# Attention pipeline: placement of the next batch's turns, the last group's ones rows on GpSimd, and the order of turns and weighted sums on TensorE

A Trainium2 kernel in raw Bass, reviewed for correctness before it was run.

## The reference

~~~python
import numpy as np
import jax
import jax.numpy as jnp
def _softmax(x, axis=-1):
    return jax.nn.softmax(x, axis=axis)
def _gelu(x):
    return jax.nn.gelu(x, approximate=True)
def _silu(x):
    return jax.nn.silu(x)
def _sigmoid(x):
    return jax.nn.sigmoid(x)
def _layernorm(x, axis=-1, eps=1e-05):
    m = jnp.mean(x, axis=axis, keepdims=True)
    v = jnp.var(x, axis=axis, keepdims=True)
    return (x - m) / jnp.sqrt(v + eps)
def _scatter_add(tgt, idx, src, axis=0):
    return tgt.at[idx].add(src)
def _segment_sum(src, seg, n):
    return jax.ops.segment_sum(src, seg, n)
kernel_name = 'mk_adaln_d1_jaxref_r4_e501ff'
def setup_inputs(seed: int=0):
    np.random.seed(seed)
    _w = jnp.asarray
    def _L0_attn_setup():
        import jax, jax.numpy as jnp
        import numpy as np
        N_HEAD = 16
        key = jax.random.key(seed)
        k1, k2, k3 = jax.random.split(key, 3)
        B, T, C = (4, 512, 512)
        x = jax.random.normal(k1, (B, T, C), dtype=jnp.float32)
        W_attn = jax.random.normal(k2, (3 * C, C), dtype=jnp.float32) * 0.02
        W_proj = jax.random.normal(k3, (C, C), dtype=jnp.float32) * 0.02
        return {'x': x, 'W_attn': W_attn, 'W_proj': W_proj}
    _L0_attn_in = _L0_attn_setup()
    def _L0_ffn_setup():
        import jax, jax.numpy as jnp
        import numpy as np
        B, P = (32, 64)
        DIMS = [512, 1024, 1024, 512]
        key = jax.random.key(seed)
        ks = jax.random.split(key, 7)
        def lin(k, fan_out, fan_in):
            s = 1.0 / np.sqrt(fan_in)
            return jax.random.uniform(k, (fan_out, fan_in), jnp.float32, -s, s)
        return {'classifier_input': jax.random.normal(ks[0], (B, P, DIMS[0]), jnp.float32), 'W1': lin(ks[1], DIMS[1], DIMS[0]), 'b1': jax.random.uniform(ks[2], (DIMS[1],), jnp.float32, -0.02, 0.02), 'W2': lin(ks[3], DIMS[2], DIMS[1]), 'b2': jax.random.uniform(ks[4], (DIMS[2],), jnp.float32, -0.02, 0.02), 'W3': lin(ks[5], DIMS[3], DIMS[2]), 'b3': jax.random.uniform(ks[6], (DIMS[3],), jnp.float32, -0.02, 0.02)}
    _L0_ffn_in = _L0_ffn_setup()
    _L0_c = _w((lambda *s: np.random.randn(*s).astype(np.float32) * 0.05)(8, 512))
    _L0_wmod = _w((lambda *s: np.random.randn(*s).astype(np.float32) * 0.05)(512, 6 * 512) * 512 ** (-0.5))
    _d = {'L0_attn_x': _L0_attn_in['x'], 'L0_attn_W_attn': _L0_attn_in['W_attn'], 'L0_attn_W_proj': _L0_attn_in['W_proj'], 'L0_ffn_W1': _L0_ffn_in['W1'], 'L0_ffn_b1': _L0_ffn_in['b1'], 'L0_ffn_W2': _L0_ffn_in['W2'], 'L0_ffn_b2': _L0_ffn_in['b2'], 'L0_ffn_W3': _L0_ffn_in['W3'], 'L0_ffn_b3': _L0_ffn_in['b3'], 'L0_c': _L0_c, 'L0_wmod': _L0_wmod}
    _x0 = _d['L0_attn_x']
    _d['L0_attn_x'] = jax.random.normal(jax.random.fold_in(jax.random.key(seed), 1), (8, 512, 512), dtype=_x0.dtype)
    del _x0
    return _d
def reference(L0_attn_x, L0_attn_W_attn, L0_attn_W_proj, L0_ffn_W1, L0_ffn_b1, L0_ffn_W2, L0_ffn_b2, L0_ffn_W3, L0_ffn_b3, L0_c, L0_wmod):
    def _L0_attn_ref(x, W_attn, W_proj):
        import jax, jax.numpy as jnp
        import numpy as np
        N_HEAD = 16
        B, T, C = x.shape
        H = N_HEAD
        d = C // H
        qkv = jnp.einsum('btc,fc->btf', x, W_attn)
        q, k, v = jnp.split(qkv, 3, axis=-1)
        q = q.reshape(B, T, H, d).transpose(0, 2, 1, 3)
        k = k.reshape(B, T, H, d).transpose(0, 2, 1, 3)
        v = v.reshape(B, T, H, d).transpose(0, 2, 1, 3)
        att = jnp.einsum('bhqd,bhkd->bhqk', q, k)
        causal = jnp.tril(jnp.ones((T, T), dtype=bool))
        att = jnp.where(causal, att, -jnp.inf)
        att = jax.nn.softmax(att / jnp.sqrt(jnp.asarray(d, att.dtype)), axis=-1)
        out = jnp.einsum('bhqk,bhkd->bhqd', att, v)
        out = out.transpose(0, 2, 1, 3).reshape(B, T, C)
        return jnp.einsum('btc,oc->bto', out, W_proj)
    def _L0_ffn_ref(classifier_input, W1, b1, W2, b2, W3, b3):
        import jax, jax.numpy as jnp
        import numpy as np
        B, P = (32, 64)
        DIMS = [512, 1024, 1024, 512]
        x = classifier_input
        x = jax.nn.relu(jnp.einsum('bpd,hd->bph', x, W1) + b1)
        x = jax.nn.relu(jnp.einsum('bpd,hd->bph', x, W2) + b2)
        out = jnp.einsum('bpd,od->bpo', x, W3) + b3
        return out
    x = L0_attn_x
    mod = (_silu(L0_c) @ L0_wmod).reshape(L0_c.shape[0], 6, 1, -1)
    sa, ca, ga, sb, cb, gb = (mod[:, 0], mod[:, 1], mod[:, 2], mod[:, 3], mod[:, 4], mod[:, 5])
    ga = (2 * (ga >= 0) - 1) * jnp.maximum(jnp.abs(ga), 0.25)
    gb = (2 * (gb >= 0) - 1) * jnp.maximum(jnp.abs(gb), 0.25)
    h = _layernorm(x, axis=-1) * (1 + ca) + sa
    x = x + ga * _L0_attn_ref(h, L0_attn_W_attn, L0_attn_W_proj)
    h = _layernorm(x, axis=-1) * (1 + cb) + sb
    x = x + gb * _L0_ffn_ref(h, L0_ffn_W1, L0_ffn_b1, L0_ffn_W2, L0_ffn_b2, L0_ffn_W3, L0_ffn_b3)
    return x
_drawn_inputs = setup_inputs
def setup_inputs(seed=0):
    import zlib
    import numpy as np
    out = dict(_drawn_inputs(seed))
    spreads = {}
    factors = {'L0_attn_W_attn': 8.0,
     'L0_attn_W_proj': 8.0,
     'L0_ffn_W1': 10.56,
     'L0_ffn_b1': 64.0,
     'L0_ffn_b2': 64.0,
     'L0_ffn_b3': 63.723,
     'L0_ffn_W2': 2.973}
    for name, (base, spread) in spreads.items():
        noise = np.random.default_rng([zlib.crc32(name.encode()), seed]).standard_normal(out[name].shape)
        drawn = base * np.exp(spread * noise) if base else spread * noise
        out[name] = jnp.asarray(drawn.astype(out[name].dtype))
    for name, factor in factors.items():
        out[name] = (out[name] * factor).astype(out[name].dtype)
    return out
~~~

## The kernel before

This version passed the check below.

Parts that the change does not touch are left out, as marked.

~~~python
from contextlib import ExitStack
import concourse.bass as bass
from concourse import mybir
F32 = mybir.dt.float32
F32R = mybir.dt.float32r
F16 = mybir.dt.float16
BF16 = mybir.dt.bfloat16
ALU = mybir.AluOpType
ACT = mybir.ActivationFunctionType
AX = mybir.AxisListType
P = 128
B, T, C = 8, 512, 512
H, D = 16, 32
F = 1024
NC_ = C // P
NF = F // P
NT = T // P
PAIRS = H // 2
GROUPS = H // 4
UNITS = 5
SOFTMAX_SCALE = float(D) ** -0.5
P_SHIFT = 12 * 0.6931471805599453
MASKED = -1e30
EPS = 1e-5
GATE_FLOOR = 0.25
VW = 3 * D + 1
TERMS = ((0, 0), (0, 1), (1, 0))
# ... lines 28 to 32 left out
class Memory:
    def __init__(self, nc, ctx):
        self.nc, self.ctx = nc, ctx
    def sb(self, name, shape, dt=F32):
        return self.ctx.enter_context(self.nc.sbuf_tensor(name, shape, dt))
    def banks(self, name, n):
        return [self.ctx.enter_context(self.nc.psum_tensor(f"{name}{i}", [P, 512], F32)) for i in range(n)]
    def sem(self, name):
        return self.ctx.enter_context(self.nc.semaphore(name))
def build(nc, x, wqkv_t, wproj_t, w1_t, b1_c, w2_t, b2_c, w3_t, b3, c_t, wmod, attn_dram, gate_dram, y_dram,
          y2_dram, x2_dram, out):
    with ExitStack() as ctx:
        mem = Memory(nc, ctx)
        ident = mem.sb("ident", [P, P])
        mod_cols = mem.sb("mod_cols", [P, 2, 2 * NC_, B])
        layer_program(nc, mem, x, wqkv_t, c_t, wmod, ident, mod_cols, attn_dram, gate_dram, y_dram, y2_dram, x2_dram,
                      wproj_t, w1_t, w2_t, w3_t, b1_c, b2_c, b3, out)
SHIFT, SCALE, GATE = range(3)
MOD_LOADS = [(3 * s + j, j) for s in range(2) for j in (SHIFT, SCALE)] + [(3 * s + GATE, s) for s in range(2)]
W_BLOCK = 2 * P
W_ORDER = [0, C, 2 * C, W_BLOCK, C + W_BLOCK, 2 * C + W_BLOCK]
BY_QUERY = ((0, 0, 3, 0), (1, 0, 2, 0), (1, 0, 0, 384), (2, 1, 3, 0), (3, 1, 2, 0), (3, 1, 0, 384),
            (4, 0, 1, 0), (4, 1, 1, 256))
BY_KEY = ((0, 0, 0, 0), (1, 0, 3, 0), (1, 0, 1, 128), (2, 1, 0, 0), (3, 1, 3, 0), (3, 1, 1, 128),
          (4, 0, 2, 0), (4, 1, 2, 256))
LO_ON_POOL = (0, 1, 3, 4)
LO_ON_DVE = (2,)
def diagonals(bank, u, by_key):
    first = {t: col if by_key else col + P * t for u2, _, t, col in (BY_KEY if by_key else BY_QUERY) if u2 == u}
    if u in (0, 2):
        at = list(first.values())[0]
        return bank[:, at:at + P]
    if u == 4:
        at = 0 if by_key else P
        return bank[:].rearrange("p (h n) -> p h n", h=2)[:, :, at:at + P]
    at = min(first.values())
    return bank[:, at:at + 2 * P].rearrange("p (h n) -> p h n", h=2)
def mask_for(mask, u):
    return mask[:] if u in (0, 2) else mask[:].unsqueeze(1).broadcast_to([P, 2, P])
TURN, QK, V = "turn", "qk", "v"
def qk(f):
    return [(QK, f, c) for c in range(NC_)]
def values(g, t):
    return [(V, g, t, i) for i in range(2)]
NEXT_FROM = 4
SEQUENCE = [(TURN, c) for c in range(NC_)] + qk(0) + qk(1) + qk(2) + qk(3) + values(0, 0) + values(0, 1) \
    + values(0, 2) + qk(4) + values(0, 3) + qk(5) + qk(6) + qk(7) \
    + values(1, 0) + values(1, 1) + values(1, 2) + values(1, 3)
SECOND_STATS_AT = [(1, 0, 3), (1, 1, 0), (1, 1, 1), (1, 1, 3)]
SECOND_NORM_AT = [(1, 2, 3), (1, 3, 0), (1, 3, 1), (1, 3, 3)]
STATS_AT = [(2, 7, 1), (2, 7, 3), (1, 0, 1), (1, 0, 3)]
NORM_AT = [(1, 1, 1), (1, 1, 3), (1, 3, 1), (1, 3, 3)]
PER_SLOT = (4, 6, 6, 6, 6, 6, 7, 7)
TURN_AT = (2, 3, 3, 4)
CARRIED_AT = (0, 0, 1, 1)
SLOT_ORDER = [(NEXT_FROM + i) % PAIRS for i in range(PAIRS)]
WORK = {p: [[] for _ in range(UNITS)] for p in SLOT_ORDER}
for i, p in enumerate(SLOT_ORDER):
    for j in range(PER_SLOT[i]):
        WORK[p][j * UNITS // PER_SLOT[i] if i else TURN_AT[j]].append(SEQUENCE[sum(PER_SLOT[:i]) + j])
CARRIED = [[item for item, at in zip(SEQUENCE[sum(PER_SLOT):], CARRIED_AT) if at == u] for u in range(UNITS)]
assert sum(PER_SLOT) + len(CARRIED_AT) == len(SEQUENCE)
def last_item(item):
    return item[0] == TURN or item[-1] == (NC_ - 1 if item[0] == QK else 1)
def row_step(at, second, b, p, u):
    for ahead in (1, 2):
        n = b + ahead
        if n < B and (ahead, p, u) in (second if n == 1 else at):
            return n, (second if n == 1 else at).index((ahead, p, u))
    return None
def unit_of(item):
    return item if item[0] == TURN else item[:-1]
ORDER = [unit_of(i) for i in SEQUENCE if last_item(i)]
LIN = len(ORDER)
assert LIN % 2 == 0
def layer_program(nc, mem, x, wqkv_t, c_t, wmod, ident, mod_cols, attn_dram, gate_dram, y_dram, y2_dram, x2_dram,
                  wproj_t, w1_t, w2_t, w3_t, b1_c, b2_c, b3, out):
    mask_qk = mem.sb("mask_qk", [P, P], BF16)
    mask_kq = mem.sb("mask_kq", [P, P], BF16)
    ident_bf = mem.sb("ident_bf", [P, P], BF16)
    cc = mem.sb("c_sb", [P, NC_, B])
    silu = mem.sb("silu", [P, NC_, B])
    stats = mem.sb("bn_stats", [P, NT, 6])
    mean_var = mem.sb("mean_var", [P, NT, 2])
    var_eps = mem.sb("var_eps", [P, NT])
    rstd = mem.sb("rstd", [P, NT])
    minus_half = mem.sb("minus_half", [P, NT])
    mod_now = mem.sb("mod_now", [P, 2 * NC_])
    row_max = mem.sb("row_max", [P, 2, 2, NT])
    max_rows = mem.sb("max_rows", [2 * NT, 2, P], F32R)
    b1_cols = mem.sb("b1_cols", [P, NF])
    b2_cols = mem.sb("b2_cols", [P, NF])
    shift = mem.sb("mlp_shift", [P, NT])
    with ExitStack() as attention_ctx:
        amem = Memory(nc, attention_ctx)
        wqk = amem.sb("wqk", [P, 2, NC_, 2 * C], F32R)
# ... lines 129 to 132 left out
        full = amem.sb("full", [P, 2, T])
        stack = [amem.sb(f"stack{g}", [P, 2, 4, T], F32R) for g in range(GROUPS // 2)]
        with ExitStack() as raw_ctx:
            raw_mem = Memory(nc, raw_ctx)
# ... lines 137 to 156 left out
        o_bank, turn_bank = amem.banks("o_bank", 1)[0], amem.banks("turn", 1)[0]
    c_in, gates_out = mem.sem("c_in"), mem.sem("gates_out")
    raw_in = [mem.sem(f"raw_in{k}") for k in range(len(W_ORDER))]
    wm_in = [mem.sem(f"wm_in{j}") for j in range(2)]
    pool_step, exp_done, silu_step, mod_mm, mod_row, mod_turned, mod_taken, gate_row, gate_step, w_hi, w_lo = (
        mem.sem(n) for n in ("pool_step", "exp_done", "silu_step", "mod_mm", "mod_row", "mod_turned", "mod_taken",
                             "gate_row", "gate_step", "w_hi", "w_lo"))
    wm_gate_in = mem.sem("wm_gate_in")
# ... lines 165 to 167 left out
    lin_done, lin_act, lin_taken, h_low = (mem.sem(n) for n in ("lin_done", "lin_act", "lin_taken", "h_low"))
    v_mid_ready, v_split = (mem.sem(n) for n in ("v_mid_ready", "v_split"))
    stack_in = [mem.sem(f"stack_in{g}") for g in range(GROUPS)]
    first_stack_in = [mem.sem(f"first_stack_in{j}") for j in range(4)]
    score_done, score_taken, max_hi, turn_done, turn_taken = (
        mem.sem(n) for n in ("score_done", "score_taken", "max_hi", "turn_done", "turn_taken"))
    max_in = [mem.sem(f"max_in{p}") for p in range(PAIRS)]
    key_done, prob_ready, lo_dve, lo_pool, pv_done, o_taken, o_scaled, consts, ones_ready = (
        mem.sem(n) for n in ("key_done", "prob_ready", "lo_dve", "lo_pool", "pv_done", "o_taken", "o_scaled",
                             "consts", "ones_ready"))
    o_out = [mem.sem(f"o_out{g}") for g in range(2)]
    LIN_CREDITS, SCORE_CREDITS, KEY_CREDITS, PV_CREDITS, SCALED_CREDITS, V_CREDITS = 2, 2, 2, 4, 2, 2
    O_CREDITS = 1
    STACK_DMAS = 3 * 4
    MOD_STEPS, GATE_STEPS = 2, 8
    WARM_UP = 16
    V_UNITS = 2 * NT
# ... lines 185 to 203 left out
    def turn_bank_of(n, c):
        return score_bank[c - 2] if n == 0 and c >= 2 else lin_bank_of((TURN, c))
    def full_of(n, c):
        return o[:, c - 2].rearrange("p t n -> p (t n)") if n == 0 and c >= 2 else full[:, c % 2, :]
# ... lines 208 to 219 left out
    def rows_on_sync(b, p):
        return p == NEXT_FROM or b == B - 1 and NEXT_FROM < p <= PAIRS
    def store_unit(b, p):
        return 3 if b == B - 1 and p > NEXT_FROM else 1
    def max_rows_of(q, part):
        return f32(stack[q // 2][3 * D + part:3 * D + part + 1, 0, 2 * (q % 2):2 * (q % 2) + 2, :])
    def work(b, p, u, more):
        if p >= PAIRS:
            return []
        late = [(b, item) for item in CARRIED[u]] if p == NEXT_FROM else []
        if p >= NEXT_FROM and not more:
            return late
        return late + [(b + 1 if p >= NEXT_FROM else b, item) for item in WORK[p][u]]
    def work_before(b, p, u, more):
        if u:
            return work(b, p, u - 1, more)
        if p:
            return work(b, p - 1, UNITS - 1, more)
        if b:
            return work(b - 1, PAIRS - 1, UNITS - 1, True)
        return [(0, item) for item in before_first()]
    def before_first():
        return [item for p in range(NEXT_FROM, PAIRS) for step in WORK[p] for item in step]
    TAIL = 4
# ... lines 244 to 251 left out
    class Released:
        def query_key_weights(self, engine):
            engine.wait_ge(lin_done, lin_no(B - 1, (QK, 2 * GROUPS - 1)) + 1)
        def unit_reached(self, engine, p, u):
            if p < PAIRS:
# ... lines 257 to 263 left out
        def query_key_parts(self, engine):
            for g in range(GROUPS):
                engine.wait_ge(stack_in[g], 16 * STACK_DMAS * B)
        def value_rest(self, engine):
            engine.wait_ge(v_split, V_CREDITS + V_UNITS * B)
        def key_scores(self, engine, pair):
            engine.wait_ge(key_done, unit_no(B - 1, pair, UNITS))
        def low_probabilities(self, engine):
            engine.wait_ge(lo_dve, len(LO_ON_DVE) * (PAIRS * B + 1))
            engine.wait_ge(lo_pool, len(LO_ON_POOL) * (PAIRS * B + 1))
        def probabilities(self, engine):
            engine.wait_ge(pv_done, PV_CREDITS + H * B)
        def outputs(self, engine):
            for g in range(2):
                engine.wait_ge(o_out[g], 16 + 16 * B * GROUPS // 2)
        def batch_output(self, engine, k):
            for g in range(2):
                engine.wait_ge(o_out[g], 16 + 16 * (GROUPS // 2) * (k + 1))
        def score_banks(self, engine):
            engine.wait_ge(score_taken, SCORE_CREDITS + unit_no(B, 0, 0))
# ... lines 284 to 292 left out
    with nc.Block() as block:
        @block.sync
        def _(sp):
# ... lines 296 to 298 left out
            def load_stack(n, g):
# ... lines 300 to 306 left out
                if n == 0 and g == 3:
                    sp.wait_ge(gates_out, 16)
                for block_row in range(3):
                    for j in range(4):
# ... lines 311 to 326 left out
            for half in range(2):
                sp.wait_ge(mod_mm, half + 1)
                load_mod(sp, 2 + half)
            load_mod(sp, 4)
            for item in before_first():
                after_item(0, item)
            def slot(b, p, first, more):
                if first and p == 0:
                    wait_apart(sp, lin_done, lin_no(b, (TURN, NC_ - 1)) + 1, (o_out[0], 16))
                    load_x(b + 1)
                if p == NEXT_FROM + 1 and b + 2 < B:
                    wait_apart(sp, lin_done, lin_no(b + 1, (TURN, NC_ - 1)) + 1, (o_out[0], 16))
                    load_x(b + 2)
                for u in range(UNITS):
                    if first and (p, u) == (3, 0):
                        sp.wait_ge(gate_step, GATE_STEPS)
                        sp.dma_start(gate_dram.rearrange("b (g n) -> b g n", g=2), gates[:]).then_inc(gates_out, 16)
                    for n, item in work(b, p, u, more):
                        after_item(n, item)
                    done = behind(b, p, 4, first)
# ... lines 347 to 352 left out
                    if u == 2 and rows_on_sync(b, p):
                        n, q = behind(b, p, 1, first)
                        sp.wait_ge(turn_taken, 1 + PAIRS * n + q + 1)
                        for part in range(2):
                            sp.dma_start(max_rows_of(q, part), f32(max_rows[:, part, :])).then_inc(max_in[q], 16)
                    if not more:
                        early(p, u)
            early, mlp_rest = mlp_sync(sp)
# ... lines 361 to 363 left out
        def _(pool):
# ... lines 365 to 368 left out
            nc.gpsimd.memset(mask_kq[:], 0.0).then_inc(pool_step, 1)
            pool.wait_ge(consts, 1)
            pool.wait_ge(pool_step, 4)
            for m in (ident, ident_bf):
                nc.gpsimd.affine_select(out=m[:], in_=m[:], compare_op=ALU.not_equal, fill=1.0, base=0,
# ... lines 374 to 376 left out
            nc.gpsimd.affine_select(out=mask_kq[:], in_=mask_kq[:], compare_op=ALU.is_ge, fill=MASKED, base=0,
                                    pattern=[[1, P]], channel_multiplier=-1).then_inc(pool_step, 1)
            pool.sem_inc(lo_pool, len(LO_ON_POOL))
            pool.sem_inc(o_scaled, SCALED_CREDITS)
            def ones(g):
                pool.wait_ge(ones_ready, g + 1)
                nc.gpsimd.memset(f32(stack[g][3 * D:3 * D + 2, 1, :, :]), 1.0).then_inc(ones_ready, 1)
            def inverse_deviation(n):
                pool.wait_ge(var_ready, n + 1)
                nc.gpsimd.tensor_tensor(rstd[:], var_eps[:], minus_half[:], ALU.pow).then_inc(rstd_ready, 1)
            nc.gpsimd.memset(v[:, :, :, 3 * D:VW], 1.0).then_inc(ones_ready, 1)
            ones(0)
            pool.wait_ge(ones_ready, 2)
            inverse_deviation(0)
            def low_part(n, item):
                if item[0] == TURN:
                    c = item[1]
                    pool.wait_ge(lin_taken, LIN_CREDITS + lin_no(n, item) + 1)
                    nc.gpsimd.tensor_tensor(h[:, 1, c, :], full_of(n, c), f32(h[:, 0, c, :]), ALU.subtract)\
                        .then_inc(h_low, 1)
                if item[0] != V or not last_item(item):
                    return
                g, t = item[1:3]
                hs = slice(g * H // 2, (g + 1) * H // 2)
                rest = full[:, ORDER.index((V, g, t)) % 2, 0:C // 2].rearrange("p (h d) -> p h d", d=D)
                pool.wait_ge(v_mid_ready, v_no(n, g, t) + 1)
                nc.gpsimd.tensor_tensor(v[:, t, hs, 0:D], rest, v[:, t, hs, 2 * D:3 * D], ALU.subtract)\
                    .then_inc(v_split, 1)
            for item in before_first():
                low_part(0, item)
            pool.wait_ge(h_low, NC_)
            pool.wait_ge(v_split, V_CREDITS + sum(item[0] == V and last_item(item) for item in before_first()))
            ones(1)
            pool.wait_ge(ones_ready, 3)
            def values_until(p):
                return V_CREDITS + sum(item[0] == V and last_item(item)
                                       for item in before_first() + [i for q in range(p) for s in WORK[q] for i in s])
            def slot(b, p, first, more):
                if first and p == 1:
                    pool.wait_ge(w_lo, len(W_ORDER))
                    pool.wait_ge(v_split, values_until(1))
                    ones(2)
                    pool.wait_ge(ones_ready, 4)
                if first and p == 4:
                    pool.wait_ge(mod_mm, 6)
                    pool.wait_ge(gates_out, 16)
                    pool.wait_ge(v_split, values_until(4))
                    pool.wait_ge(lo_pool, 3 * len(LO_ON_POOL))
                    ones(3)
                    pool.wait_ge(ones_ready, 1 + GROUPS)
                for u in range(UNITS):
                    key = behind(b, p, 2, first)
                    if key and u in LO_ON_POOL:
                        pool.wait_ge(prob_ready, KEY_CREDITS + unit_no(*key, u) + 1)
                        nc.gpsimd.tensor_tensor(prob_lo[:, key[1] % 2, u, :], prob[:, u, :],
                                                prob_hi[:, key[1] % 2, u, :], ALU.subtract).then_inc(lo_pool, 1)
                    done = behind(b, p, 4, first)
                    if u == 0 and done:
                        n, q = done
                        pool.wait_ge(o_taken, O_CREDITS + H * n + 2 * q + 2)
                        g = q // 2
                        if q % 2 == 0:
                            pool.wait_ge(o_out[g % 2], 16 + 16 * (GROUPS // 2 * n + g // 2))
                        nc.gpsimd.tensor_tensor(
                            o[:, g % 2, :, q % 2 * 2 * D:(q % 2 + 1) * 2 * D].rearrange("p t (h d) -> p t h d", h=2),
                            o_sum[:, q % 2], o_rcp[:, q % 2].to_broadcast([P, NT, 2, D]), ALU.mult)\
                            .then_inc(o_scaled, 1)
                    for n, item in work(b, p, u, more):
                        low_part(n, item)
                    if more and (p, u) == ((2, 1) if first else (0, 4)):
                        inverse_deviation(b + 1)
                    if not more:
                        early(p, u)
            early, mlp_rest = mlp_pool(pool)
            over_batches(pool, slot)
            mlp_rest()
        @block.scalar
        def _(act):
            act.dma_start(cc[:], c_t.rearrange("(c p) b -> p c b", p=P)).then_inc(c_in, 16)
            for i in range(2):
                load_mod(act, i)
            act.sem_inc(prob_ready, KEY_CREDITS)
            act.sem_inc(turn_taken, 1)
            act.sem_inc(max_in[PAIRS - 1], 32)
            def modulate(n, c):
                if c == 0:
                    act.wait_ge(mod_ready, n + 1)
                if c < 2:
                    act.wait_ge(v_split, V_CREDITS - 1 + c + V_UNITS * n)
                elif n:
                    act.wait_ge(h_low, NC_ * n + c - 1)
                nc.scalar.activation(full_of(n, c), turn_bank_of(n, c)[:], ACT.Identity,
                                     scale=mod_now[:, NC_ + c:NC_ + c + 1], bias=mod_now[:, c:c + 1])\
                    .then_inc(lin_act, 1)
# ... lines 471 to 482 left out
            def after_item(n, item, very_first=False):
# ... lines 484 to 486 left out
                if item[0] == QK and item[1] % 2 == 0 and not (very_first and item[1] < 4):
                    g = item[1] // 2
                    act.wait_ge(stack_in[(g - 2) % GROUPS], 16 * STACK_DMAS * (n + 1 if g >= 2 else n))
                    if n == 0 and g == 2:
                        for j in range(4):
                            act.wait_ge(first_stack_in[j], 16 * 3)
                act.wait_ge(lin_done, lin_no(n, unit) + 1)
                if item[0] == TURN:
                    modulate(n, item[1])
                elif item[0] == QK:
# ... lines 497 to 504 left out
            def take_row(s, j):
                act.wait_ge(mod_mm, 2 * s + j + 1)
                nc.scalar.copy(mod_rows[:, s, j], key_bank[j][0:B, :]).then_inc(mod_row, 1)
            def take_gate(g):
                act.wait_ge(mod_mm, 4 + g + 1)
                act.wait_ge(w_lo, len(W_ORDER))
                nc.scalar.copy(gates[:, g], (key_bank[0], o_bank)[g][0:B, :]).then_inc(gate_row, 1)
            for j in range(2):
                take_row(0, j)
            weights_high(0)
            for item in before_first():
                after_item(0, item, very_first=True)
                if item == (TURN, 1):
                    weights_high(1)
                if item == (TURN, NC_ - 1):
                    weights_high(2)
                if item == (QK, 1, NC_ - 1):
                    for k in range(3, len(W_ORDER)):
                        weights_high(k)
            def slot(b, p, first, more):
                if first and p == 2:
                    act.wait_ge(mod_turned, 2)
                for u in range(UNITS):
# ... lines 528 to 535 left out
                    if key:
# ... lines 537 to 543 left out
                        if u in LO_ON_DVE:
                            act.wait_ge(lo_dve, len(LO_ON_DVE) * (PAIRS * n + q) + LO_ON_DVE.index(u) + 1)
                        else:
                            act.wait_ge(lo_pool, len(LO_ON_POOL) * (PAIRS * n + q) + LO_ON_POOL.index(u) + 1)
                        nc.scalar.activation(prob[:, u, :], bank[:], ACT.Exp, scale=SOFTMAX_SCALE, bias=P_SHIFT)\
                            .then_inc(prob_ready, 1)
                    for n, item in work_before(b, p, u, more):
                        if item[0] == V and last_item(item):
                            v_middle_parts(n, item[1], item[2])
                    turned = behind(b, p, 1, first)
                    if u == 2 and turned and not rows_on_sync(b, p):
                        n, q = turned
                        act.wait_ge(turn_taken, 1 + PAIRS * n + q + 1)
                        for part in range(2):
                            act.dma_start(max_rows_of(q, part), f32(max_rows[:, part, :])).then_inc(max_in[q], 16)
                    for n, item in work(b, p, u, more):
                        after_item(n, item)
                    if not more:
                        early(p, u)
            early, mlp_rest = mlp_act(act)
# ... lines 564 to 566 left out
        def _(dve):
            dve.sem_inc(lin_taken, LIN_CREDITS)
            dve.sem_inc(v_split, V_CREDITS)
            dve.sem_inc(score_taken, SCORE_CREDITS)
            dve.sem_inc(lo_dve, len(LO_ON_DVE))
            dve.sem_inc(o_taken, O_CREDITS)
            def row_stats(n, tiles):
# ... lines 574 to 597 left out
            def v_rest(n, g, t):
                hs = slice(g * H // 2, (g + 1) * H // 2)
                before = v_before(g, t)
                if before:
                    dve.wait_ge(v_split, V_CREDITS + V_UNITS * n + before)
                rest = heads(full[:, ORDER.index((V, g, t)) % 2, 0:C // 2])
                nc.vector.tensor_tensor(rest, heads(lin_bank_of((V, g, t))[:, 0:C // 2]), v[:, t, hs, D:2 * D],
                                        ALU.subtract).then_inc(lin_taken, 1)
            def after_item(n, item):
                if not last_item(item):
                    return
                if item[0] == TURN:
                    dve.wait_ge(lin_act, lin_no(n, item) + 1)
                    h_high(n, item[1])
# ... lines 612 to 664 left out
            def gather_output(n, q, hh):
# ... lines 666 to 672 left out
                nc.vector.reciprocal(o_rcp[:, q % 2, :, hh, :], parts[:, :, 3 * D:VW]).then_inc(o_taken, 1)
            def slot(b, p, first, more):
                for u in range(UNITS):
                    if first and p == 0 and u in (1, 3):
# ... lines 677 to 693 left out
                    if weighted and u in (2, 4):
                        gather_output(*weighted, u // 2 - 1)
                    if p < PAIRS:
                        bank = score_bank[(UNITS * p + u) % 2]
# ... lines 698 to 707 left out
                    if key and u in LO_ON_DVE:
                        dve.wait_ge(prob_ready, KEY_CREDITS + unit_no(*key, u) + 1)
                        nc.vector.tensor_tensor(prob_lo[:, key[1] % 2, u, :], prob[:, u, :],
                                                prob_hi[:, key[1] % 2, u, :], ALU.subtract).then_inc(lo_dve, 1)
                    for n, item in work(b, p, u, more):
                        after_item(n, item)
                    stats_of = row_step(STATS_AT, SECOND_STATS_AT, b, p, u)
# ... lines 715 to 721 left out
                    if rows_of:
                        n, t = rows_of
                        normalise(n, (t,))
                    if not more:
                        early(p, u)
            early, mlp_rest = mlp_dve(dve)
# ... lines 728 to 730 left out
        def _(pe):
# ... lines 732 to 748 left out
            def v_terms(n, g, t, i):
# ... lines 750 to 757 left out
                return mm
            def do_item(n, item):
                if n == 0 and item in (qk(0)[0], qk(1)[0]):
                    pe.wait_ge(lin_taken, LIN_CREDITS + item[1] + 1)
                elif (item[0] == TURN or item[-1] == 0) and not (n == 0 and item[0] == TURN):
                    pe.wait_ge(lin_taken, lin_no(n, unit_of(item)) + 1)
                if item[0] == TURN:
                    mm = turn(n, item[1])
                elif item[0] == QK:
# ... lines 767 to 775 left out
            def condition_row(bank, weights):
                for c in range(NC_):
                    mm = nc.tensor.matmul(bank[0:B, :], silu[:, c, :], weights[:, c, :],
                                          start=(c == 0), stop=(c == NC_ - 1))
                mm.then_inc(mod_mm, 1)
            def mod_row_of(s, j):
                pe.wait_ge(wm_in[j], 16 * (s + 1))
# ... lines 783 to 808 left out
            for item in first_items:
                do_item(0, item)
                if item == (TURN, 1):
                    mod_columns(0)
            def masks(b, p, u, key):
# ... lines 814 to 836 left out
            def scores_by_key(b, p, u):
# ... lines 838 to 846 left out
                mm.then_inc(key_done, 1)
            def weighted_values(b, p, hh):
                head = 2 * p + hh
                if hh == 0:
                    pe.wait_ge(lo_dve, len(LO_ON_DVE) * (PAIRS * b + p + 2))
                    pe.wait_ge(lo_pool, len(LO_ON_POOL) * (PAIRS * b + p + 2))
                    if p % (PAIRS // 2) == 0:
                        pe.wait_ge(v_split, V_CREDITS + V_UNITS * b + NT * (p // (PAIRS // 2) + 1))
                pe.wait_ge(o_taken, O_CREDITS + H * b + head)
                place = {t: (u, col) for u, h2, t, col in BY_KEY if h2 == hh}
                for i in range(NT):
                    for j in range(i + 1):
                        u, col = place[j]
                        at = col + P * (i - j)
                        for part, low in ((prob_hi, 0), (prob_lo, D)):
                            mm = nc.tensor.matmul(o_bank[:, i * VW + low:(i + 1) * VW], part[:, p % 2, u, at:at + P],
                                                  v[:, j, head, low:VW], start=(j == 0 and part is prob_hi),
                                                  stop=(j == i and part is prob_lo))
                mm.then_inc(pv_done, 1)
            def slot(b, p, first, more):
                if first and p == 2:
                    pe.wait_ge(gate_row, 1)
                    pe.wait_ge(ones_ready, 3)
                if first and p == 3:
                    pe.wait_ge(gate_row, 2)
                if first and p == 6:
                    pe.wait_ge(ones_ready, 1 + GROUPS)
                for u in range(UNITS):
                    if first and p == 0 and u in (1, 3):
                        mod_row_of(1, u // 2)
                    if first and (p, u) == (1, 2):
                        gate_row_of(0)
                    if first and (p, u) == (1, 4):
                        mod_columns(1)
                    if first and (p, u) == (2, 2):
                        gate_row_of(1)
                    key = behind(b, p, 2, first)
                    masks(b, p, u, key)
                    if p < PAIRS:
                        scores_by_query(b, p, u)
                    if key:
                        scores_by_key(*key, u)
                    turned = behind(b, p, 1, first)
                    if u == 1 and turned:
                        n, q = turned
                        pe.wait_ge(score_taken, SCORE_CREDITS + unit_no(n, q, UNITS))
                        pe.wait_ge(turn_taken, PAIRS * n + q + 1)
                        nc.tensor.transpose(turn_bank[0:2 * NT, 0:P],
                                            row_max[:, q % 2].rearrange("p h t -> p (h t)"), ident[:])\
                            .then_inc(turn_done, 1)
                    weighted = behind(b, p, 3, first)
                    items = work(b, p, u, more)
                    turns = [item for n, item in items if item[0] == TURN]
                    for n, item in items:
                        if weighted and u == 3 and len(turns) == 2 and item == turns[1]:
                            weighted_values(*weighted, 1)
                        do_item(n, item)
                    if weighted and (u == 1 or u == 3 and len(turns) < 2):
                        weighted_values(*weighted, u // 2)
                    if not more:
                        early(p, u)
            early, mlp_rest = mlp_pe(pe)
            over_batches(pe, slot)
            mlp_rest()
HB = T // 2
END_OF_LAYERS = 10240
EXPAND, MIDDLE, CONTRACT = range(3)
CHUNKS = 3 * B
STEPS = 7
K_TILES, M_TILES, BANKS = (2, 4, 4), (4, 4, 2), (2, 2, 1)
SUMS = ("a", "b", "e", "a", "b", "e", "b")
FRESH = (True, True, True, False, True, True, False)
BLOCKS = ((0, 0), (0, 1), (1, 0), (1, 1))
C11, C12, C21, C22 = range(4)
RAW_OPS = {0: 0, 3: 2, 6: 3}
TEMP_OPS = {4: 0, 5: 1}
MADE_OPS = {0: C11, 3: C21, 5: C22}
SUM_OPS = (2, 4, 1, 6)
X2_AT = {B + 1: (0, 1), B + 2: (2,), B + 3: (3,), B + 4: (4,), B + 5: (5,), B + 6: (6, 7)}
def layer(n):
    return n // B
def op_no(n, s):
    return STEPS * n + s
def sum_no(n, i):
    return 4 * n + i
def done_no(n, s, bank):
    if layer(n) < CONTRACT:
        return 2 * op_no(n, s) + bank
    return 2 * STEPS * CONTRACT * B + op_no(n - CONTRACT * B, s)
U2, U3, Y22, Y21, Y12 = range(5)
def post_no(n, what, bank):
    if n == B - 1 and what in (Y21, Y12):
        what = Y21 + Y12 - what
    if layer(n) < CONTRACT:
        return 10 * n + 2 * what + bank
    return 10 * CONTRACT * B + 5 * (n - CONTRACT * B) + what
def p1_no(n, bank):
    return 2 * n + bank if layer(n) < CONTRACT else 2 * CONTRACT * B + n - CONTRACT * B
RELU_ORDER = (C11, C22, C21, C12)
def relu_no(n, block, m):
    return 16 * n + 4 * RELU_ORDER.index(block) + m
TURNED, PROJ, ROWS = "turned", "proj", "rows"
AUX_AT = {(0, 3): [(PROJ, 1, 2)], (1, 3): [(PROJ, 1, 3)],
# ... lines 950 to 954 left out
AUX_FIRST = [(TURNED, 0, i) for i in range(4)] + [(PROJ, 0, i) for i in range(4)] + [(TURNED, 1, i) for i in range(4)] \
    + [(PROJ, 1, 0)] + [(ROWS, 0, i) for i in range(4)] + [(PROJ, 1, 1)]
ROWS_FIRST = [(7, 3), (8, 1), (8, 3), (9, 0)]
TURN_FIRST = [(5, 3), (5, 4), (6, 0), (6, 1)]
PROJECT_FIRST = {(6, 4): (0,), **{(7, u): (1 + u,) for u in range(UNITS)}, **{(8, u): (6 + 2 * u, 7 + 2 * u) for u in range(UNITS)}}
AUX = AUX_FIRST + [item for k in range(B) for s in range(STEPS) for m in range(4) for item in aux_at(k, s, m)]
AUX_NO = {item: i for i, item in enumerate(AUX)}
W_NEED = [("proj", 0), ("proj", 1)] + [(EXPAND, s) for s in range(STEPS)] \
    + [(MIDDLE, s, half) for s in (4, 0, 1, 2, 3, 6, 5) for half in range(2)] + [(CONTRACT, s) for s in range(STEPS)]
W_NO = {item: i for i, item in enumerate(W_NEED)}
# ... lines 965 to 969 left out
def mlp(nc, mem, x, attn_dram, gate_dram, y_dram, y2_dram, x2_dram, wproj_t, w1_t, w2_t, w3_t, b1_c, b2_c, b3, ident,
        mod_cols, out, stats, mean_var, var_eps, rstd, minus_half, b1_cols, b2_cols, shift, released):
    middle_ctx, contract_ctx = ExitStack(), ExitStack()
    with middle_ctx:
        mmem = Memory(nc, middle_ctx)
        w2_pairs = {s: twins(mmem, f"w2_{s}", [P, 2, 4, 512]) for s in (1, 5, 2, 0, 4, 3, 6)}
        w2_whole, w2 = ({s: pair[i] for s, pair in w2_pairs.items()} for i in range(2))
        s3, s2, s4 = (mmem.sb(f"y_sum{i}", [P, 2, 512]) for i in (3, 2, 4))
        gb_row = mmem.sb("gate_mlp_row", [P, C])
# ... lines 979 to 983 left out
    with contract_ctx:
# ... lines 985 to 990 left out
        gb = cmem.sb("gate_mlp", [P, 2, C])
        w3_whole, w3 = ({s: pair[i] for s, pair in w3_pairs.items()} for i in range(2))
    wproj_whole, wproj = twins(mem, "wproj", [P, 2, NC_, C])
    xn = mem.sb("norm_tiles", [P, NT, C])
# ... lines 995 to 1091 left out
    def sync_side(sp):
# ... lines 1093 to 1342 left out
        return early, rest
    def pool_side(pool):
        def inverse_deviation(k):
            pool.wait_ge(var_ready, k + 1)
            nc.gpsimd.tensor_tensor(rstd[:], var_eps[:], minus_half[:], ALU.pow).then_inc(rstd_ready, 1)
        def early(p, u):
# ... lines 1349 to 2155 left out
def kernel(L0_attn_x, L0_attn_W_attn, L0_attn_W_proj, L0_ffn_W1, L0_ffn_b1, L0_ffn_W2, L0_ffn_b2, L0_ffn_W3,
# ... lines 2157 to 2169 left out
    ins = {k: nc.dram_tensor(k, a.shape, mybir.dt.from_np(a.dtype), kind="ExternalInput").ap()
           for k, a in arrays.items()}
    attn_dram = nc.dram_tensor("attn_dram", (B, T, C), F32, kind="Internal").ap()
    gate_dram = nc.dram_tensor("gate_dram", (B, 2 * C), F32, kind="Internal").ap()
    y_dram = nc.dram_tensor("y_dram", (B, 4, P, 2 * T), F32, kind="Internal").ap()
    y2_dram = nc.dram_tensor("y2_dram", (B, STEPS, P, 2 * T), F32, kind="Internal").ap()
    x2_dram = nc.dram_tensor("x2_dram", (B, T, C), F32, kind="Internal").ap()
    out = nc.dram_tensor("out", (B, T, C), F32, kind="ExternalOutput").ap()
# ... lines 2178 to 2181 left out
~~~

## The change

The four turns of the next batch are spread one per unit over units 1 to 4 of slot 4, instead of two sharing unit 3. TensorE then no longer needs the special case that put a weighted sum between two turns, so the weighted sums simply follow the unit's items at units 1 and 3. GpSimd fills the ones rows of the last stack later, at slot 5 unit 3, so that waiting for the gates does not hold up its work at the head of slot 4. TensorE still waits for those rows at the start of slot 6.

~~~diff
--- before.py
+++ after.py
@@ -82,9 +82,9 @@
 SECOND_NORM_AT = [(1, 2, 3), (1, 3, 0), (1, 3, 1), (1, 3, 3)]
 STATS_AT = [(2, 7, 1), (2, 7, 3), (1, 0, 1), (1, 0, 3)]
 NORM_AT = [(1, 1, 1), (1, 1, 3), (1, 3, 1), (1, 3, 3)]
 PER_SLOT = (4, 6, 6, 6, 6, 6, 7, 7)
-TURN_AT = (2, 3, 3, 4)
+TURN_AT = (1, 2, 3, 4)
 CARRIED_AT = (0, 0, 1, 1)
 SLOT_ORDER = [(NEXT_FROM + i) % PAIRS for i in range(PAIRS)]
 WORK = {p: [[] for _ in range(UNITS)] for p in SLOT_ORDER}
 for i, p in enumerate(SLOT_ORDER):
@@ -416,16 +416,16 @@
                     pool.wait_ge(w_lo, len(W_ORDER))
                     pool.wait_ge(v_split, values_until(1))
                     ones(2)
                     pool.wait_ge(ones_ready, 4)
-                if first and p == 4:
-                    pool.wait_ge(mod_mm, 6)
-                    pool.wait_ge(gates_out, 16)
-                    pool.wait_ge(v_split, values_until(4))
-                    pool.wait_ge(lo_pool, 3 * len(LO_ON_POOL))
-                    ones(3)
-                    pool.wait_ge(ones_ready, 1 + GROUPS)
                 for u in range(UNITS):
+                    if first and (p, u) == (5, 3):
+                        pool.wait_ge(mod_mm, 6)
+                        pool.wait_ge(gates_out, 16)
+                        pool.wait_ge(v_split, values_until(4))
+                        pool.wait_ge(lo_pool, 3 * len(LO_ON_POOL))
+                        ones(3)
+                        pool.wait_ge(ones_ready, 1 + GROUPS)
                     key = behind(b, p, 2, first)
                     if key and u in LO_ON_POOL:
                         pool.wait_ge(prob_ready, KEY_CREDITS + unit_no(*key, u) + 1)
                         nc.gpsimd.tensor_tensor(prob_lo[:, key[1] % 2, u, :], prob[:, u, :],
@@ -893,16 +893,12 @@
                         pe.wait_ge(turn_taken, PAIRS * n + q + 1)
                         nc.tensor.transpose(turn_bank[0:2 * NT, 0:P],
                                             row_max[:, q % 2].rearrange("p h t -> p (h t)"), ident[:])\
                             .then_inc(turn_done, 1)
+                    for n, item in work(b, p, u, more):
+                        do_item(n, item)
                     weighted = behind(b, p, 3, first)
-                    items = work(b, p, u, more)
-                    turns = [item for n, item in items if item[0] == TURN]
-                    for n, item in items:
-                        if weighted and u == 3 and len(turns) == 2 and item == turns[1]:
-                            weighted_values(*weighted, 1)
-                        do_item(n, item)
-                    if weighted and (u == 1 or u == 3 and len(turns) < 2):
+                    if weighted and u in (1, 3):
                         weighted_values(*weighted, u // 2)
                     if not more:
                         early(p, u)
             early, mlp_rest = mlp_pe(pe)
~~~

## The check

The check is the build for the chip, then a run in the instruction-level simulator with its race detector on. The run must end, and the outputs must be finite and agree with the reference within bounds. The ways it can end:

A. it passes
B. a data race: two accesses to the same memory (SBUF, PSUM or DRAM) that nothing orders, a PSUM bank conflict among them
C. a semaphore race: a wait that different increments can meet, or an increment or clear that is not ordered with a wait and can change what the wait sees
D. deadlock or hang: instructions wait on each other for ever, whether the build finds the cycle, the simulator stops, or the run times out
E. NaN or inf turns up in an output or on the way
F. wrong values: finite, but they differ from the reference by more than the check allows
G. a read of memory that was never written or still holds another tile's data, or an access out of bounds
H. the build refuses the kernel: no space, an operand or instruction that the hardware rules do not allow, or a check of the builder such as low-precision accumulation
I. the chip stops the program with an error

## The review, before the run

**Order of items.** `SEQUENCE` and `ORDER` are unchanged, so every `lin_no`, `v_no` and bank parity is unchanged. The carried items are values(1,2) at (4,0) and values(1,3) at (4,1). Turn 0 now shares (4,1) with values(1,3), and `return late + [...]` keeps the values first on every engine.

**`full` reuse (next batch n=1).**
- V(1,2) is number 18 in `ORDER` and uses half 0. V(1,3) is number 19 and uses half 1.
- `modulate(1,0)` waits for `v_split` ≥ 2-1+0+8 = 9, which is two credits plus seven units, the seventh being V(1,2).
- `modulate(1,1)` waits for 10, which includes V(1,3).
- Turns 2 and 3 wait for `h_low` ≥ 5 and ≥ 6. No reuse is left unordered.

**Cycle at (4,1).**
- ScalarE's turn 0 needs GpSimd's V(1,2) low part from (4,0). That needs `v_middle_parts` for V(1,2), which ScalarE emits through `work_before` at (4,1), ahead of `after_item`.
- TensorE's turn 0 needs `lin_taken` ≥ 21, so unit 18 must be taken; V(1,2)'s `v_rest` belongs to VectorE's (4,0) work.
- VectorE's `lin_act` wait at (4,1) therefore has only earlier producers.

**Cycle at (4,2).** Turn 1 needs V(1,3) split. ScalarE emits that middle part at (4,2) before the turn, and GpSimd consumes it in its (4,1) work. This closes.

**Turns 2 and 3.** They need units two back, taken by VectorE at (4,1) and (4,2), so these close too.

**`h` overwrite.** `h_high` of the new batch follows `lin_act`, which follows turn 0's `lin_done`. TensorE runs turn 0 after V(1,3), so the old readers of `h` are finished.

**Weighted sums.** Pair 1 at (4,1) needs `lo_pool` ≥ 12, `lo_dve` ≥ 3 and `o_taken` ≥ 3, all produced in slot 3. Its second head at (4,3) needs `o_taken` ≥ 4, from the gather at (4,2), which needs only the first head. Putting turn 2 before it adds only a wait on VectorE's (4,1). The removed branch served only two turns in one unit, which no longer occurs.

**Ones of stack 3.**
- The memset still follows `mod_mm` ≥ 6 and `gates_out` ≥ 16, the waits that cover earlier users of the storage.
- It writes partitions 96–97 of half 1. `load_stack` fills three blocks of 32 rows, and `max_rows_of` writes half 0, so neither overlaps it.
- Group 3 is first scored in slot 6, behind `pe.wait_ge(ones_ready, 1 + GROUPS)`. Ones for group 2 (count 4) come earlier.
- GpSimd reaches (5,3) on work TensorE issues by (5,1), so the slot 6 wait cannot close a loop. `load_stack(0, 3)` visibly takes its own `gates_out` wait and so does not lean on GpSimd's.

**Least trusted place.** The moved block keeps `values_until(4)` = 8 and `3 * len(LO_ON_POOL)` = 12. At slot 4 these drained GpSimd exactly. At (5,3) `lo_pool` is heading to 18, `v_split` to 10, and turn and output work has also been issued, so the block no longer drains the engine. That matters only if something undrained touches the memset's bytes. Those operations touch `prob_lo`, `v`, `h` and `o`, which are live alongside stack 3, and nothing on GpSimd reads the ones back. `ones` still chains on `ones_ready` ≥ 4 and is waited for afterwards.

**Mod columns.** The line that raises `mod_ready` is not shown. The last normalise for the next batch is at (3,3), before the new (4,1). A producer placed by slot between (4,1) and (4,2) would deadlock, but nothing suggests one.

**Numerics, shapes, build.** Operands, dtypes, start/stop flags and allocations are unchanged.

Chances: A 82%, B 6%, C 2%, D 7%, E 0.5%, F 1%, G 1%, H 0.5%, I 0%.

Forecast: A

## The result

The version failed with a data race.

~~~text
RaceCondition: Serialization hazard (Pool instruction with Q7 core 6 writing SBUF partitions 96-111 then Pool instruction with Q7 core 0 writing SBUF partitions 96-111): the earlier instruction is Pool instruction #52 and engine Pool is only synchronized with Pool instructions through #45 when the current instruction issues; two Q7 cores both reading, or both writing, the same 16 SBUF partitions at the same time can corrupt data and hang the Pool engine (seen on trn2 hardware). Make the Pool engine wait for the earlier instruction's completion before it issues the current one.
Earlier instruction:
I-1527 :  PL TensorTensor wait:S[prob_ready]>=19 out=[dt.float16@prob_lo_set+3072:[[5120, 128], [1, 512]]] in=[dt.float32@prob_set+512:[[2560, 128], [1, 512]], dt.float16@prob_hi_set+3072:[[5120, 128], [1, 512]]] op=AluOpType.subtract  update:S[lo_pool]++1
Current instruction:
I-1533 :  PL Memset wait:S[ones_ready]>=4 out=[dt.float32@stack3_set+395264:[[4096, 2], [1, 2048]]] mode=Const constant=1065353216  update:S[ones_ready]++1
~~~

## The repair

A later version passed the same check. Against the failing version:

~~~diff
--- before.py
+++ after.py
@@ -415,20 +415,19 @@
                 if first and p == 1:
                     pool.wait_ge(w_lo, len(W_ORDER))
                     pool.wait_ge(v_split, values_until(1))
                     ones(2)
                     pool.wait_ge(ones_ready, 4)
                 for u in range(UNITS):
                     if first and (p, u) == (5, 3):
                         pool.wait_ge(mod_mm, 6)
                         pool.wait_ge(gates_out, 16)
-                        pool.wait_ge(v_split, values_until(4))
-                        pool.wait_ge(lo_pool, 3 * len(LO_ON_POOL))
+                        pool.wait_ge(lo_pool, 4 * len(LO_ON_POOL) + sum(w < 3 for w in LO_ON_POOL))
                         ones(3)
                         pool.wait_ge(ones_ready, 1 + GROUPS)
                     key = behind(b, p, 2, first)
                     if key and u in LO_ON_POOL:
                         pool.wait_ge(prob_ready, KEY_CREDITS + unit_no(*key, u) + 1)
                         nc.gpsimd.tensor_tensor(prob_lo[:, key[1] % 2, u, :], prob[:, u, :],
                                                 prob_hi[:, key[1] % 2, u, :], ALU.subtract).then_inc(lo_pool, 1)
                     done = behind(b, p, 4, first)
                     if u == 0 and done:
~~~

## Why

**The fault.** The block around `ones(3)` was moved from the head of slot 4 to slot 5, unit 3, with its wait targets unchanged. Those targets no longer cover the Pool instructions issued just before the memset.

**The earlier instruction.** I-1527 waits for `prob_ready>=19`. With `KEY_CREDITS` = 2 and the `+ 1` in the code, that is unit number 16, which at five units a pair is pair 3, unit 1. The offsets agree: `prob_lo_set+3072` is (5·1 + 1)·512, and the `prob` input at +512 is unit 1. GpSimd works two slots behind, so this subtraction is issued at (5,1). At (5,2) GpSimd issues nothing, because unit 2 is not in `LO_ON_POOL` and slot 5's items are all `QK`. The memset at (5,3) comes before that unit's own subtraction, so it directly follows I-1527.

**The counts.** `lo_pool` starts at 4. Pairs 0, 1 and 2 add 12 and pair 3 adds two by (5,1), giving 18. The kept wait asks for `3 * len(LO_ON_POOL)` = 12, which pair 1 already met in slot 3. `values_until(4)` = 8 is also met in slot 3, by values(1,1). `mod_mm`, `gates_out` and `ones_ready>=4` do not cover slot 4 or 5 subtractions either.

**Why "through #45".** Counting compute instructions back from #52:
- #51 is pair 1's output product, and #50 is pair 3's unit 0.
- #49 is turn 3, #48 is pair 2's unit 4, and #47 is turn 2.
- #46 is pair 2's unit 3, and #45 is turn 1.

`modulate(1,3)` waits for `h_low` ≥ 6, which is turn 1, and GpSimd's turn 3 follows it through `lin_taken`. That chain matches the message, provided only compute instructions are numbered.

**Why this is a hazard.** No byte is shared. I-1527 covers 128 partitions, and the message has core 6 writing 96-111 for it. The memset covers two partitions from 96 (`[[4096, 2], [1, 2048]]`), and the message gives those to core 0. Core 0 may finish its share of I-1527 and start the memset while core 6 is still writing to the same 16 partitions.

In the version before, the last Pool instruction ahead of the block was values(1,1) at (3,4), and `v_split` ≥ 8 waited for exactly that. The two waits were the drain.

**The repair.** `pool.wait_ge(lo_pool, 4 * len(LO_ON_POOL) + sum(w < 3 for w in LO_ON_POOL))` asks for 16 + 2 = 18, the completion of I-1527 itself. It is the last instruction before the memset and spans all cores. Each core takes instructions in order, so everything earlier is finished too. This cures the overlap and does not merely silence the check.

Dropping the `v_split` wait is cleanup: the value work it covered is earlier in the same stream. `mod_mm` and `gates_out` stay and have no part in the fault.

`TURN_AT` and the TensorE reordering are both kept in the repaired version, which passed, so neither is the cause. Moving the block with the old `TURN_AT` should fail the same way (not run). The message names one pair only; it does not show whether the checker would also have listed #46 to #51.

## On a chip

By the tool's own text this can harm a chip: two Q7 cores writing the same 16 partitions at once "can corrupt data and hang the Pool engine (seen on trn2 hardware)". The Trainium skill's "GPSIMD Engine Reference" supports the overlap in time, since it says a core starts the next Pool instruction while other cores may still be writing the previous one; this kernel itself was not run on a chip.

## The review in hindsight

The review found the exact place and the exact number. It saw that the old waits "drained GpSimd exactly", that `lo_pool` was heading to 18 against a wait for 12, and that "the block no longer drains the engine". The step that went wrong is the next one: "That matters only if something undrained touches the memset's bytes." It assumed that only overlapping bytes or a read-back can conflict between two Pool instructions, and it gave B 6%.

The code argued against that. `lo_pool` and `v_split` count GpSimd's writes of `prob_lo` and `v`, which the memset does not touch, so waits on them before the memset point to a drain of the engine. `ones(1)` and `ones(2)` also sit behind Pool-progress waits, and every `ones` call at a shifted start partition is waited for afterwards. A drain written that consistently has a purpose, and moving it means its counts must be taken again.

The core assignment was harder to foresee. The "GPSIMD Engine Reference" of the Trainium skill gives partitions 96-111 to core 6 for ordinary compute, whereas the message gives the memset there to core 0.

## What to carry to other kernels

When a block of waits is moved later in an engine's stream, recompute each target at the new place: a count that drained the engine before may already be met there. On GpSimd, a memset that starts at a high partition can be served by a different Q7 core than the full-width instruction before it, so it needs that instruction's completion even when no byte is shared. A wait on a semaphore unrelated to the next instruction's operands can be a sign of such a drain, and should be kept exact.
